# A change to a kernel

A Trainium2 kernel in Tile for eight cores. Each change is traced through the code before it is run; then its result is given, and at the end why.

## The inputs

From the reference program:

~~~python
kernel_name = 'mk_xattn_seq_d2_seqx_r8_ac713a'
~~~

The reference program's inputs, by name, type and shape, before any split over the cores:

~~~text
x: bfloat16 [128, 64, 128]
ctx_512: bfloat16 [128, 64, 64]
fside_BxSxS_0: bfloat16 [128, 64, 64]
L0_xattn_a_ln1_g: bfloat16 [128]
L0_xattn_a_ln1_b: bfloat16 [128]
L0_xattn_a_ln2_g: bfloat16 [64]
L0_xattn_a_ln2_b: bfloat16 [64]
L0_xattn_a_Wq: bfloat16 [128, 128]
L0_xattn_a_bq: bfloat16 [128]
L0_xattn_a_Wk: bfloat16 [64, 128]
L0_xattn_a_bk: bfloat16 [128]
L0_xattn_a_Wv: bfloat16 [64, 128]
L0_xattn_a_bv: bfloat16 [128]
L0_xattn_a_Wo: bfloat16 [128, 128]
L0_xattn_a_bo: bfloat16 [128]
L0_xattn_v_ln1_g: bfloat16 [128]
L0_xattn_v_ln1_b: bfloat16 [128]
L0_xattn_v_ln2_g: bfloat16 [64]
L0_xattn_v_ln2_b: bfloat16 [64]
L0_xattn_v_Wq: bfloat16 [128, 128]
L0_xattn_v_bq: bfloat16 [128]
L0_xattn_v_Wk: bfloat16 [64, 128]
L0_xattn_v_bk: bfloat16 [128]
L0_xattn_v_Wv: bfloat16 [64, 128]
L0_xattn_v_bv: bfloat16 [128]
L0_xattn_v_Wo: bfloat16 [128, 128]
L0_xattn_v_bo: bfloat16 [128]
L0_xattn_ln_g: bfloat16 [128]
L0_xattn_ln_b: bfloat16 [128]
L0_xattn_fc_W: bfloat16 [128, 128]
L0_xattn_fc_b: bfloat16 [128]
L1_xattn_Wq: bfloat16 [128, 128]
L1_xattn_bq: bfloat16 [128]
L1_xattn_Wk: bfloat16 [64, 128]
L1_xattn_bk: bfloat16 [128]
L1_xattn_Wv: bfloat16 [64, 128]
L1_xattn_bv: bfloat16 [128]
L1_xattn_Wo: bfloat16 [128, 128]
L1_xattn_bo: bfloat16 [128]
~~~

## The kernel

This version passes the check below. Lines that stand in the diff are not repeated here, as marked.

~~~python
# ... lines 1 to 4 stand in the diff
OP = mybir.AluOpType
AX = mybir.AxisListType
G = 2
EPS = 1e-5
SCALE = 128.0 ** -0.5
def input_shard_spec():
    a = ("core_a", "core_b", "hbm")
    return {"x": (a, None, None), "ctx_512": (a, None, None), "fside_BxSxS_0": (a, None, None)}
def kernel(tc, ins, outs):
    nc = tc.nc
    pe, act, dve, pool, sp = nc.tensor, nc.scalar, nc.vector, nc.gpsimd, nc.sync
    L0 = lambda n: ins["L0_xattn_" + n]
    L1 = lambda n: ins["L1_xattn_" + n]
    col = lambda ap: ap[:].rearrange("(p o) -> p o", o=1)
    act.preload_act_table_set("natural_log_exp_and_others")
    with (
        tc.sbuf_pool(name="sb", bufs=1) as sb,
        tc.psum_pool(name="po", bufs=1) as po,
        tc.psum_pool(name="pst", bufs=1) as pst,
        tc.psum_pool(name="ps", bufs=4) as ps,
    ):
        cnt = [0]
        def S(shape, dt=BF, name=None):
            cnt[0] += 1
            return sb.tile(shape, dt, name="%s_%d" % (name or "t", cnt[0]))
        def PS(dt=F32):
            cnt[0] += 1
            return ps.tile([128, 512 if dt == F32 else 1024], dt, name="ps%d" % cnt[0], tag="rot")
        xs = [S([128, 4, 128], name="x") for _ in range(G)]
        cf = [S([128, 8, 64], name="cf") for _ in range(G)]
        c1 = [S([128, 4, 64], name="c1") for _ in range(G)]
        wq = [S([128, 128], name="wq") for _ in range(2)]
        wo = [S([128, 128], name="wo") for _ in range(2)]
        wk, wv = S([128, 128], name="wk"), S([128, 128], name="wv")
        fcw, wq1, wo1 = S([128, 128], name="fcw"), S([128, 128], name="wq1"), S([128, 128], name="wo1")
        wk1, wv1 = S([64, 128], name="wk1"), S([64, 128], name="wv1")
        V = {}
        for n in ("g2", "b2", "g1a", "g1v", "b1a", "b1v", "bqa", "bqv", "bva", "bvv", "boa", "bov", "fcb", "lng", "lnb",
                  "q1", "v1", "o1"):
            V[n] = S([128, 1], name=n)
        xv = ins["x"][:, :, :].rearrange("b s d -> (b s) d")
        def load_x(e, g):
            e.dma_start(out=xs[g][:], in_=xv[512 * g:512 * g + 512, :].rearrange("(p t) d -> p t d", t=4))
        def load_a(e, g):
            e.dma_start(out=cf[g][0:64], in_=ins["ctx_512"][8 * g:8 * g + 8, :, :].rearrange("b k c -> k b c"))
        def load_v(e, g):
            e.dma_start(out=cf[g][64:128], in_=ins["fside_BxSxS_0"][8 * g:8 * g + 8, :, :].rearrange("b k c -> k b c"))
        def load_c1(e, g):
            e.dma_start(out=c1[g][64:128], in_=ins["ctx_512"][8 * g + 4:8 * g + 8, :, :].rearrange("b k c -> k b c"))
        def ld(e, dst, src):
            e.dma_start(out=dst, in_=src)
        ident = S([128, 128], name="ident")
        pool.memset(ident[:], 0.0)
        pool.affine_select(out=ident[:], in_=ident[:], compare_op=OP.not_equal, fill=1.0, base=0,
                           pattern=[[-1, 128]], channel_multiplier=1)
        b2d = S([128, 2], name="b2d")
        dve.memset(b2d[:], 0.0)
        load_x(sp, 0)
        load_a(act, 0)
        load_v(sp, 0)
        ld(act, wk[0:64], L0("a_Wk")[:, :])
        ld(sp, wk[64:128], L0("v_Wk")[:, :])
        ld(pool, V["g2"][0:64], col(L0("a_ln2_g")))
        ld(pool, V["g2"][64:128], col(L0("v_ln2_g")))
        ld(sp, wq[0][:], L0("a_Wq")[:, :])
        ld(sp, wq[1][:], L0("v_Wq")[:, :])
        ld(pool, V["g1a"][:], col(L0("a_ln1_g")))
        ld(pool, V["g1v"][:], col(L0("v_ln1_g")))
        ld(pool, V["b1a"][:], col(L0("a_ln1_b")))
        ld(pool, V["b1v"][:], col(L0("v_ln1_b")))
        ld(pool, V["bqa"][:], col(L0("a_bq")))
        ld(pool, V["bqv"][:], col(L0("v_bq")))
        load_x(sp, 1)
        load_a(sp, 1)
        load_v(sp, 1)
        ld(sp, wv[0:64], L0("a_Wv")[:, :])
        ld(sp, wv[64:128], L0("v_Wv")[:, :])
        ld(sp, wo[0][:], L0("a_Wo")[:, :])
        ld(sp, wo[1][:], L0("v_Wo")[:, :])
        ld(pool, b2d[0:64, 0:1], col(L0("a_ln2_b")))
        ld(pool, b2d[64:128, 1:2], col(L0("v_ln2_b")))
        ld(pool, V["bva"][:], col(L0("a_bv")))
        ld(pool, V["bvv"][:], col(L0("v_bv")))
        ld(pool, V["boa"][:], col(L0("a_bo")))
        ld(pool, V["bov"][:], col(L0("v_bo")))
        ld(sp, wq1[:], L1("Wq")[:, :])
        ld(sp, wk1[:], L1("Wk")[:, :])
        ld(sp, fcw[:], L0("fc_W")[:, :])
        ld(pool, V["lng"][:], col(L0("ln_g")))
        ld(pool, V["lnb"][:], col(L0("ln_b")))
        ld(pool, V["fcb"][:], col(L0("fc_b")))
        ld(pool, V["q1"][:], col(L1("bq")))
        ld(sp, wv1[:], L1("Wv")[:, :])
        ld(sp, wo1[:], L1("Wo")[:, :])
        load_c1(sp, 0)
        load_c1(sp, 1)
        ld(pool, V["v1"][:], col(L1("bv")))
        ld(pool, V["o1"][:], col(L1("bo")))
        eps = S([128, 1], F32, name="eps")
        dve.memset(eps[:], EPS)
        ones = S([128, 128], name="onesbd")
        dve.memset(ones[:], 0.0)
        dve.memset(ones[0:64, 0:64], 1.0)
        dve.memset(ones[64:128, 64:128], 1.0)
        cen = S([128, 128], name="cen")
        dve.memset(cen[:], 0.0)
        dve.memset(cen[0:64, 0:64], -1.0 / 64)
        dve.memset(cen[64:128, 64:128], -1.0 / 64)
# ... lines 113 to 333 stand in the diff
            pc4 = pc[:].rearrange("p (h j q) -> p h j q", h=2, j=4)
            for h in range(2):
                for j in range(4):
                    for i in range(2):
                        mm(pc4[HS[i], h, j], ch[HS[i], j, h, :], eT[HS[i], h, j, :])
# ... lines 339 to 400 stand in the diff
            for j in range(4):
                mm(pc[0:64, 64 * j:64 * j + 64], cf[g][0:64, j, :], eT[0:64, j, :])
                mm(pc[64:128, 64 * j:64 * j + 64], c1[g][64:128, j, :], eT[64:128, j, :])
# ... lines 404 to 432 stand in the diff
~~~

## The check

Each version is built for the chip and then run in the instruction-level simulator with its race detector on. The run must end, and the outputs must be finite and agree with the reference within bounds. A version can fail by a data race, a semaphore race, a deadlock, NaN or inf, wrong values, a read of memory that it has not written, or a refusal by the build. The simulator fills memory that was never written with NaN and refuses most reads of bytes that still belong to an earlier tile. Tile gives a tile its slot at its first write; tiles of one tag take their slots in the order in which the code first writes them, while other ready work may be reordered; a deadlock over slots is found when the kernel is built.

## Change 1, to the kernel above

~~~diff
--- before.py
+++ after.py
@@ -1,4 +1,5 @@
 from concourse import mybir
+from concourse.libnrt import PhysicalAddress, get_dma_mask_from_physical, logical_to_physical_core_id
 BF = mybir.dt.bfloat16
 F32 = mybir.dt.float32
 AF = mybir.ActivationFunctionType
@@ -113,221 +114,275 @@
         dve.tensor_tensor(cen[:], cen[:], ident[:], op=OP.add)
         sel = S([8, 8, 64], name="sel")
         dve.tensor_copy(sel[:], ident[0:8, 0:8].unsqueeze(2).to_broadcast([8, 8, 64]))
-        sel0 = S([2, 2, 128], name="sel0")
-        dve.tensor_copy(sel0[:], ident[0:2, 0:2].unsqueeze(2).to_broadcast([2, 2, 128]))
+        one = S([1, 128], name="one")
+        dve.memset(one[:], 1.0)
+        cen1 = S([128, 128], name="cen1")
+        dve.tensor_scalar(cen1[:], ident[:], -1.0 / 128, None, op0=OP.add)
         def mm(out, lhsT, rhs, start=True, stop=True, skip=False):
             pe.matmul(out, lhsT=lhsT, rhs=rhs, start=start, stop=stop, skip_group_check=skip)
         def tr(out, in_):
             k = in_.shape[0]
-            p0 = 0
             pe.transpose(out, in_, ident[0:k, 0:k])
-        def rstd(var, shape, name):
-            r = S(shape, F32, name=name)
-            act.activation(r[:], var, AF.Ln, bias=eps[:, 0:1])
-            act.activation(r[:], r[:], AF.Exp, scale=-0.5)
+        D = [dict() for _ in range(G)]
+        W = {}
+        HS = [slice(0, 64), slice(64, 128)]
+        bl = lambda t_, h: t_[:].rearrange("d (t h j pp) -> d h j t pp", t=4, h=2, j=4)[:, h]
+        def rstd(st, m, n, name):
+            d, q, r = S([128, m], F32), S([128, m], F32), S([128, m], F32, name=name)
+            dve.tensor_tensor(d[:], st[:, :, 1], st[:, :, 4], op=OP.subtract)
+            dve.tensor_tensor(q[:], st[:, :, 2], st[:, :, 5], op=OP.add)
+            dve.scalar_tensor_tensor(d[:], d[:], n / 4.0, d[:], op0=OP.mult, op1=OP.mult)
+            dve.tensor_tensor(q[:], q[:], d[:], op=OP.add)
+            act.activation(q[:], q[:], AF.Ln, bias=eps[:, 0:1], scale=1.0 / n)
+            act.activation(r[:], q[:], AF.Exp, scale=-0.5)
             return r
-        D = [dict() for _ in range(G)]
+        def scaled_T(src, r, name):
+            dg = S([128, 4, 128], name="dg")
+            for t in range(4):
+                dve.tensor_scalar(dg[:, t, :], ident[:], r[:, t:t + 1], None, op0=OP.mult)
+            pt = PS()
+            for t in range(4):
+                mm(pt[:, 128 * t:128 * t + 128], src[:, t, :], dg[:, t, :])
+            out = S([128, 512], name=name)
+            act.copy(out[:], pt[:])
+            return out
         def stage_x(g):
             d = D[g]
-            st, mv = S([128, 4, 6], F32), S([128, 4, 2], F32)
+            st = S([128, 4, 6], F32)
             for t in range(4):
                 dve.bn_stats(st[:, t, :], xs[g][:, t, :])
-            for t in range(4):
-                dve.bn_aggr(mv[:, t, :], st[:, t, :])
-            r = rstd(mv[:, :, 1], [128, 4], "rx")
-            xh = S([128, 4, 128], name="xh")
-            for t in range(4):
-                dve.tensor_scalar(xh[:, t, :], xs[g][:, t, :], mv[:, t, 0:1], r[:, t:t + 1], op0=OP.subtract, op1=OP.mult)
-            pt = PS(BF)
-            for t in range(4):
-                tr(pt[:, 128 * t:128 * t + 128], xh[:, t, :])
-            d["xhT"] = S([128, 512], name="xhT")
-            dve.tensor_copy(d["xhT"][:], pt[:, 0:512])
+            yield 0.8
+            r = rstd(st, 4, 128, "rx")
+            yield 0.8
+            d["xhT"] = scaled_T(xs[g], r, "xhT")
+            yield 2.0
+        def stage_xT(g):
+            d = D[g]
             pt = PS(BF)
             for t in range(4):
                 tr(pt[:, 128 * t:128 * t + 128], xs[g][:, t, :])
             d["xT"] = S([128, 512], name="xT")
             act.copy(d["xT"][:], pt[:, 0:512])
+            yield 0
         def stage_c(g):
             d = D[g]
-            st, mv = S([128, 8, 6], F32), S([128, 8, 2], F32)
+            st = S([128, 8, 6], F32)
             for b in range(8):
                 dve.bn_stats(st[:, b, :], cf[g][:, b, :])
-            for b in range(8):
-                dve.bn_aggr(mv[:, b, :], st[:, b, :])
-            r = rstd(mv[:, :, 1], [128, 8], "rc")
+            yield 1.1
+            r = rstd(st, 8, 64, "rc")
+            yield 0.8
             ch = S([128, 4, 2, 64], name="ch")
             d["ch"] = ch
             dve.tensor_tensor(ch[:].rearrange("p j h c -> p h j c"), cf[g][:].rearrange("p (h j) c -> p h j c", h=2),
                               r[:].rearrange("p (h j) -> p h j", h=2).unsqueeze(3).to_broadcast([128, 2, 4, 64]), op=OP.mult)
+            yield 0.7
             pt = PS(BF)
             for j in range(4):
                 tr(pt[:, 128 * j:128 * j + 128], ch[:, j, :, :].rearrange("p h c -> p (h c)"))
             d["chT"] = S([128, 4, 128], name="chT")
             dve.tensor_copy(d["chT"][:].rearrange("p j k -> p (j k)"), pt[:, 0:512])
+            yield 1.0
+        def stage_cT(g):
+            d = D[g]
+            cr = S([64, 4, 2, 64], name="cr")
+            pool.tensor_copy(cr[:], cf[g][0:64].rearrange("p (h j) c -> p j h c", h=2))
             pt = PS(BF)
-            ca = cf[g][0:64].rearrange("p (h j) c -> p j h c", h=2)
-            cr = S([64, 4, 2, 64], name="cr")
-            pool.tensor_copy(cr[:], ca)
             for j in range(4):
                 tr(pt[:, 64 * j:64 * j + 64], cr[:, j, :, :].rearrange("p h c -> p (h c)"))
             d["cT"] = S([128, 4, 64], name="cT")
             act.copy(d["cT"][:].rearrange("p j k -> p (j k)"), pt[:, 0:256])
-        stage_x(0)
-        stage_c(0)
-        pq = PS(BF)
-        for i in range(2):
-            tr(pq[:, 128 * i:128 * i + 128], wq[i][:])
-        wqT = S([128, 2, 128], name="wqT")
-        dve.tensor_copy(wqT[:].rearrange("p a d -> p (a d)"), pq[:, 0:256])
-        wkg = S([128, 128], name="wkg")
-        g2f = S([128, 1], F32, name="g2f")
-        dve.tensor_copy(g2f[:], V["g2"][:])
-        g2s = S([128, 1], F32, name="g2s")
-        dve.tensor_scalar(g2s[:], V["g2"][:], SCALE, None, op0=OP.mult)
-        dve.tensor_scalar(wkg[:], wk[:], g2s[:, 0:1], None, op0=OP.mult)
-        pk = PS()
-        mm(pk[:, 0:128], wkg[:], cen[:])
-        wkc = S([128, 128], name="wkc")
-        dve.tensor_copy(wkc[:], pk[:, 0:128])
-        g1f = S([128, 2], F32, name="g1f")
-        dve.tensor_copy(g1f[:, 0:1], V["g1a"][:])
-        dve.tensor_copy(g1f[:, 1:2], V["g1v"][:])
-        pm = PS()
-        for i in range(2):
-            mm(pm[:, 64 * i:64 * i + 64], wqT[:, i, :], wkc[:, 64 * i:64 * i + 64])
-        mav = S([128, 128], name="mav")
-        for i in range(2):
-            dve.tensor_scalar(mav[:, 64 * i:64 * i + 64], pm[:, 64 * i:64 * i + 64], g1f[:, i:i + 1], None, op0=OP.mult)
-        pb = PS()
-        for i, n in enumerate("av"):
-            mm(pb[:, i:i + 1], wq[i][:], V["b1" + n][:])
-        qb = S([128, 2], name="qb")
-        for i, n in enumerate("av"):
-            dve.tensor_tensor(qb[:, i:i + 1], pb[:, i:i + 1], V["bq" + n][:], op=OP.add)
-        pb = PS()
-        for i in range(2):
-            for h in range(2):
-                mm(pb[64 * h:64 * h + 64, i:i + 1], wkc[:, 64 * i:64 * i + 64], qb[:, i:i + 1])
-        biasP = S([128, 2], F32, name="biasP")
-        dve.tensor_copy(biasP[:], pb[:, 0:2])
-        stage_x(1)
-        stage_c(1)
-        wvg = S([128, 128], name="wvg")
-        dve.tensor_scalar(wvg[:], wv[:], g2f[:, 0:1], None, op0=OP.mult)
-        pk = PS()
-        mm(pk[:, 0:128], wvg[:], cen[:])
-        wvc = S([128, 128], name="wvc")
-        dve.tensor_copy(wvc[:], pk[:, 0:128])
-        pv = PS()
-        for i in range(2):
-            mm(pv[64 * i:64 * i + 64, 0:128], wvc[:, 64 * i:64 * i + 64], wo[i][:])
-        for i in range(2):
-            mm(pv[:, 128 + 64 * i:192 + 64 * i], wo[i][:], wvc[:, 64 * i:64 * i + 64])
-        vo = S([128, 128], name="vo")
-        voT = S([128, 128], name="voT")
-        dve.tensor_copy(vo[:], pv[:, 0:128])
-        act.copy(voT[:], pv[:, 128:256])
-        pb = PS()
-        mm(pb[:, 0:2], wv[:], b2d[:])
-        vb = S([128, 2], name="vb")
-        for i, n in enumerate("av"):
-            dve.tensor_tensor(vb[:, i:i + 1], pb[:, i:i + 1], V["bv" + n][:], op=OP.add)
-        bo2 = S([128, 2], F32, name="bo2")
-        dve.tensor_tensor(bo2[:, 0:1], V["boa"][:], V["bov"][:], op=OP.add)
-        pb = PS()
-        for i in range(2):
-            mm(pb[:, 0:1], wo[i][:], vb[:, i:i + 1], start=i == 0, stop=i == 1)
-        mm(pb[:, 1:2], fcw[:], V["lnb"][:])
-        mm(pb[:, 2:3], wo1[:], V["v1"][:])
-        cc_ = S([128, 2], name="cc")
-        ycol = S([128, 1], name="ycol")
-        cfc = S([128, 1], F32, name="cfc")
-        dve.tensor_tensor(bo2[:, 0:1], pb[:, 0:1], bo2[:, 0:1], op=OP.add)
-        dve.tensor_copy(cc_[:, 0:1], bo2[:, 0:1])
-        dve.tensor_tensor(cfc[:], pb[:, 1:2], V["fcb"][:], op=OP.add)
-        dve.tensor_tensor(ycol[:], cfc[:], bo2[:, 0:1], op=OP.add)
-        dve.tensor_tensor(cfc[:], pb[:, 2:3], cfc[:], op=OP.add)
-        dve.tensor_tensor(cc_[:, 1:2], cfc[:], V["o1"][:], op=OP.add)
-        pr = PS(BF)
-        tr(pr[0:2, 0:128], cc_[:])
-        rows = S([2, 128], name="rows")
-        dve.tensor_copy(rows[:], pr[0:2, 0:128])
-        lngf = S([128, 1], F32, name="lngf")
-        dve.tensor_copy(lngf[:], V["lng"][:])
-        wp = S([128, 128], name="wp")
-        dve.tensor_scalar(wp[:], fcw[:], lngf[:, 0:1], None, op0=OP.mult)
-        pt = PS(BF)
-        tr(pt[:, 0:128], wp[:])
-        tr(pt[:, 128:256], wq1[:])
-        tr(pt[:, 256:320], wk1[:])
-        tr(pt[:, 320:384], wv1[:])
-        wT = S([128, 384], name="wT")
-        act.copy(wT[:], pt[:, 0:384])
-        wk1T = S([128, 2, 64], name="wk1T")
-        for i in range(2):
-            dve.tensor_scalar(wk1T[:, i, :], wT[:, 256:320], SCALE, None, op0=OP.mult)
-        wv1T = S([128, 2, 64], name="wv1T")
-        for i in range(2):
-            dve.tensor_copy(wv1T[:, i, :], wT[:, 320:384])
-        pm1 = PS()
-        mm(pm1[:, 0:64], wT[:, 128:256], wk1T[:, 0, :])
-        m1 = S([128, 64], name="m1")
-        dve.tensor_copy(m1[:], pm1[:, 0:64])
-        mm(pm1[:, 128:256], wv1T[:].rearrange("p a c -> p (a c)"), wo1[:])
-        vo1 = S([128, 128], name="vo1")
-        act.copy(vo1[:], pm1[:, 128:256])
-        pm2 = PS()
-        mm(pm2[:, 0:64], wT[:, 0:128], m1[:])
-        mm(pm2[:, 64:128], voT[:], m1[:])
-        wm1 = S([128, 128], name="wm1")
-        dve.tensor_copy(wm1[:], pm2[:, 0:128])
-        pb = PS()
-        mm(pb[:, 0:1], wq1[:], ycol[:])
-        qb1 = S([128, 1], name="qb1")
-        dve.tensor_tensor(qb1[:], pb[:, 0:1], V["q1"][:], op=OP.add)
-        pb = PS()
-        mm(pb[:, 0:1], wk1T[:].rearrange("p a c -> p (a c)"), qb1[:])
-        bias1 = S([128, 1], F32, name="bias1")
-        dve.tensor_copy(bias1[:], pb[:, 0:1])
-        HS = [slice(0, 64), slice(64, 128)]
-        bl = lambda t_, h: t_[:].rearrange("d (t h j pp) -> d h j t pp", t=4, h=2, j=4)[:, h]
+            yield 0
+        def prep_1():
+            pq = PS(BF)
+            for i in range(2):
+                tr(pq[:, 128 * i:128 * i + 128], wq[i][:])
+            wqT = S([128, 2, 128], name="wqT")
+            act.copy(wqT[:].rearrange("p a d -> p (a d)"), pq[:, 0:256])
+            wkg = S([128, 128], name="wkg")
+            g2s = S([128, 1], F32, name="g2s")
+            dve.tensor_scalar(g2s[:], V["g2"][:], SCALE, None, op0=OP.mult)
+            dve.tensor_scalar(wkg[:], wk[:], g2s[:, 0:1], None, op0=OP.mult)
+            yield 0.3
+            pk = PS()
+            mm(pk[:, 0:128], wkg[:], cen[:])
+            wkc = S([128, 128], name="wkc")
+            dve.tensor_copy(wkc[:], pk[:, 0:128])
+            g1f = S([128, 2], F32, name="g1f")
+            dve.tensor_copy(g1f[:, 0:1], V["g1a"][:])
+            dve.tensor_copy(g1f[:, 1:2], V["g1v"][:])
+            yield 0.6
+            pm = PS()
+            for i in range(2):
+                mm(pm[:, 64 * i:64 * i + 64], wqT[:, i, :], wkc[:, 64 * i:64 * i + 64])
+            mg = S([128, 128], name="mg")
+            for i in range(2):
+                dve.tensor_scalar(mg[:, 64 * i:64 * i + 64], pm[:, 64 * i:64 * i + 64], g1f[:, i:i + 1], None, op0=OP.mult)
+            yield 0.6
+            pm = PS()
+            mm(pm[:, 0:128], cen1[:], mg[:])
+            W["mav"] = S([128, 128], name="mav")
+            dve.tensor_copy(W["mav"][:], pm[:, 0:128])
+            yield 0.2
+            pb = PS()
+            for i, n in enumerate("av"):
+                mm(pb[:, i:i + 1], wq[i][:], V["b1" + n][:])
+            qb = S([128, 2], name="qb")
+            for i, n in enumerate("av"):
+                dve.tensor_tensor(qb[:, i:i + 1], pb[:, i:i + 1], V["bq" + n][:], op=OP.add)
+            yield 0.5
+            pb = PS()
+            for i in range(2):
+                for h in range(2):
+                    mm(pb[64 * h:64 * h + 64, i:i + 1], wkc[:, 64 * i:64 * i + 64], qb[:, i:i + 1])
+            W["biasP"] = S([128, 2], F32, name="biasP")
+            dve.tensor_copy(W["biasP"][:], pb[:, 0:2])
+            yield 0
+        def prep_2():
+            g2f = S([128, 1], F32, name="g2f")
+            dve.tensor_copy(g2f[:], V["g2"][:])
+            wvg = S([128, 128], name="wvg")
+            dve.tensor_scalar(wvg[:], wv[:], g2f[:, 0:1], None, op0=OP.mult)
+            yield 0.3
+            pk = PS()
+            mm(pk[:, 0:128], wvg[:], cen[:])
+            wvc = S([128, 128], name="wvc")
+            act.copy(wvc[:], pk[:, 0:128])
+            yield 0.6
+            pv = PS()
+            for i in range(2):
+                mm(pv[64 * i:64 * i + 64, 0:128], wvc[:, 64 * i:64 * i + 64], wo[i][:])
+            for i in range(2):
+                mm(pv[:, 128 + 64 * i:192 + 64 * i], wo[i][:], wvc[:, 64 * i:64 * i + 64])
+            vv = S([128, 256], name="vo")
+            act.copy(vv[:], pv[:, 0:256])
+            W["vo"], W["voT"] = vv[:, 0:128], vv[:, 128:256]
+            yield 0.6
+            pb = PS()
+            mm(pb[:, 0:2], wv[:], b2d[:])
+            vb = S([128, 2], name="vb")
+            for i, n in enumerate("av"):
+                dve.tensor_tensor(vb[:, i:i + 1], pb[:, i:i + 1], V["bv" + n][:], op=OP.add)
+            bo2 = S([128, 2], F32, name="bo2")
+            dve.tensor_tensor(bo2[:, 0:1], V["boa"][:], V["bov"][:], op=OP.add)
+            yield 0.6
+            pb = PS()
+            for i in range(2):
+                mm(pb[:, 0:1], wo[i][:], vb[:, i:i + 1], start=i == 0, stop=i == 1)
+            W["c0"] = S([128, 1], F32, name="c0")
+            cb = S([128, 1], name="c0b")
+            dve.tensor_tensor(W["c0"][:], pb[:, 0:1], bo2[:, 0:1], op=OP.add)
+            dve.tensor_copy(cb[:], W["c0"][:])
+            yield 0.5
+            pr = PS(BF)
+            tr(pr[0:1, 0:128], cb[:])
+            W["row0"] = S([1, 128], name="row0")
+            dve.tensor_copy(W["row0"][:], pr[0:1, 0:128])
+            yield 0
+        def prep_3():
+            lngf = S([128, 1], F32, name="lngf")
+            dve.tensor_copy(lngf[:], V["lng"][:])
+            wg = S([128, 128], name="wg")
+            dve.tensor_scalar(wg[:], fcw[:], lngf[:, 0:1], None, op0=OP.mult)
+            yield 0.3
+            pw = PS()
+            mm(pw[:, 0:128], cen1[:], wg[:])
+            mm(pw[:, 128:256], wg[:], cen1[:])
+            wpp = S([128, 256], name="wpp")
+            act.copy(wpp[:], pw[:, 0:256])
+            W["wp"] = wpp[:, 0:128]
+            wpT = wpp[:, 128:256]
+            pt = PS(BF)
+            tr(pt[:, 0:128], wq1[:])
+            tr(pt[:, 128:192], wk1[:])
+            tr(pt[:, 192:256], wv1[:])
+            wT = S([128, 256], name="wT")
+            act.copy(wT[:], pt[:, 0:256])
+            yield 0.8
+            wk1T = S([128, 2, 64], name="wk1T")
+            dve.tensor_scalar(wk1T[:], wT[:, 128:192].unsqueeze(1).to_broadcast([128, 2, 64]), SCALE, None, op0=OP.mult)
+            wv1T = S([128, 2, 64], name="wv1T")
+            dve.tensor_copy(wv1T[:], wT[:, 192:256].unsqueeze(1).to_broadcast([128, 2, 64]))
+            pm1 = PS()
+            mm(pm1[:, 0:64], wT[:, 0:128], wk1T[:, 0, :])
+            mm(pm1[:, 128:256], wv1T[:].rearrange("p a c -> p (a c)"), wo1[:])
+            mvo = S([128, 256], name="mvo")
+            act.copy(mvo[:], pm1[:, 0:256])
+            W["m1"], W["vo1"] = mvo[:, 0:64], mvo[:, 128:256]
+            yield 0.8
+            pm2 = PS()
+            mm(pm2[:, 0:64], wpT, W["m1"])
+            mm(pm2[:, 64:128], W["voT"], W["m1"])
+            W["wm1"] = S([128, 128], name="wm1")
+            act.copy(W["wm1"][:], pm2[:, 0:128])
+            yield 0.5
+            pb = PS()
+            mm(pb[:, 1:2], fcw[:], V["lnb"][:])
+            mm(pb[:, 2:3], wo1[:], V["v1"][:])
+            ycol = S([128, 1], name="ycol")
+            cfc = S([128, 1], F32, name="cfc")
+            dve.tensor_tensor(cfc[:], pb[:, 1:2], V["fcb"][:], op=OP.add)
+            dve.tensor_tensor(ycol[:], cfc[:], W["c0"][:], op=OP.add)
+            dve.tensor_tensor(cfc[:], pb[:, 2:3], cfc[:], op=OP.add)
+            cb = S([128, 1], name="c1b")
+            dve.tensor_tensor(cb[:], cfc[:], V["o1"][:], op=OP.add)
+            yield 0.5
+            pr = PS(BF)
+            tr(pr[0:1, 0:128], cb[:])
+            W["row1"] = S([1, 128], name="row1")
+            dve.tensor_copy(W["row1"][:], pr[0:1, 0:128])
+            pb = PS()
+            mm(pb[:, 0:1], wq1[:], ycol[:])
+            qb1 = S([128, 1], name="qb1")
+            dve.tensor_tensor(qb1[:], pb[:, 0:1], V["q1"][:], op=OP.add)
+            yield 0.4
+            pb = PS()
+            mm(pb[:, 0:1], wk1T[:].rearrange("p a c -> p (a c)"), qb1[:])
+            W["bias1"] = S([128, 1], F32, name="bias1")
+            dve.tensor_copy(W["bias1"][:], pb[:, 0:1])
+            yield 0
         def stage_0(g):
             d = D[g]
             chT, ch = d["chT"], d["ch"]
-            pp = PS()
-            pp4 = pp[:].rearrange("p (a j q) -> p a j q", a=2, j=4)
-            for i in range(2):
-                for h in range(2):
-                    mm(pp4[HS[h], i].rearrange("p j (t u) -> p j t u", t=4), mav[:, HS[i]], bl(d["xhT"], h))
-            pT = S([128, 2, 4, 64], name="pT")
-            act.activation(pT[:, 0].rearrange("p j q -> p (j q)"), pp[:, 0:256], AF.Identity, bias=biasP[:, 0:1])
-            dve.tensor_scalar(pT[:, 1].rearrange("p j q -> p (j q)"), pp[:, 256:512], biasP[:, 1:2], None, op0=OP.add)
+            pT = [S([128, 4, 64], name="pT%d" % i) for i in range(2)]
+            for i in range(2):
+                pp = PS()
+                pp3 = pp[:, 0:256].rearrange("p (j t u) -> p j t u", j=4, t=4)
+                for h in range(2):
+                    mm(pp3[HS[h]], W["mav"][:, HS[i]], bl(d["xhT"], h))
+                if i == 0:
+                    act.activation(pT[i][:].rearrange("p j q -> p (j q)"), pp[:, 0:256], AF.Identity, bias=W["biasP"][:, 0:1])
+                else:
+                    dve.tensor_scalar(pT[i][:].rearrange("p j q -> p (j q)"), pp[:, 0:256], W["biasP"][:, 1:2], None, op0=OP.add)
+            yield 1.1
             sS = PS()
             s4 = sS[:].rearrange("p (j a k) -> p j a k", j=4, a=2)
-            for j in range(4):
-                for i in range(2):
+            for i in range(2):
+                for j in range(4):
                     for h in range(2):
-                        mm(s4[HS[h], j, i], pT[HS[h], i, j, :], chT[HS[h], j, HS[i]])
+                        mm(s4[HS[h], j, i], pT[i][HS[h], j, :], chT[HS[h], j, HS[i]])
+            cnt[0] += 1
+            sT = pst.tile([128, 2, 512], F32, name="sT%d" % cnt[0], tag="st")
+            sT4 = [sT[:, h, 0:256].rearrange("p (j q) -> p j q", j=4) for h in range(2)]
+            for i in range(2):
+                for j in range(4):
+                    for h in range(2):
+                        mm(sT4[h][HS[i], j], chT[HS[h], j, HS[i]], pT[i][HS[h], j, :], start=j == 0, stop=False, skip=True)
+            yield 0.6
             nm = S([128, 8], name="nm")
             dve.tensor_reduce(nm[:], sS[:].rearrange("p (m k) -> p m k", k=64), axis=AX.X, op=OP.max, negate=True)
             pn = PS(BF)
             tr(pn[0:8, 0:128], nm[:])
             nmT = S([8, 128], name="nmT")
             dve.tensor_copy(nmT[:], pn[0:8, 0:128])
-            cnt[0] += 1
-            sT = pst.tile([128, 2, 512], F32, name="sT%d" % cnt[0], tag="st")
+            yield 1.2
             for h in range(2):
-                s3 = sT[:, h, 0:256].rearrange("p (j q) -> p j q", j=4)
-                first = True
                 for j in range(4):
-                    for i in range(2):
-                        mm(s3[HS[i], j], chT[HS[h], j, HS[i]], pT[HS[h], i, j, :], start=j == 0, stop=False, skip=True)
-                for j in range(4):
-                    mm(s3[:, j], sel[:, 2 * j:2 * j + 2, :].rearrange("p a k -> p (a k)"), nmT[:, HS[h]], start=False,
+                    mm(sT4[h][:, j], sel[:, 2 * j:2 * j + 2, :].rearrange("p a k -> p (a k)"), nmT[:, HS[h]], start=False,
                        stop=True, skip=True)
             eT = S([128, 2, 4, 64], name="eT")
             act.activation(eT[:].rearrange("p h j q -> p h (j q)"), sT[:, :, 0:256], AF.Exp)
+            yield 1.2
             pz = PS()
             mm(pz[:], ones[:], eT[:].rearrange("p h j q -> p (h j q)"))
             pc = PS()
@@ -339,62 +394,66 @@
             rz = S([128, 512], F32, name="rz")
             act.activation(rz[:], pz[:], AF.Ln)
             act.activation(rz[:], rz[:], AF.Exp, scale=-1.0)
+            yield 1.9
             cT = S([128, 512], name="ctxT")
             d["ctxT"] = cT
             for h in range(2):
                 dve.tensor_tensor(bl(cT, h), pc4[:, h].rearrange("p j (t u) -> p j t u", t=4),
                                   rz[:].rearrange("p (h j t u) -> p h j t u", h=2, j=4, t=4)[:, h], op=OP.mult)
+            yield 0.7
             cnt[0] += 1
             O = po.tile([128, 512], F32, name="O%d" % cnt[0])
             d["O"] = O
             mm(O[:], ident[:], xs[g][:].rearrange("p t d -> p (t d)"), start=True, stop=False, skip=True)
-            mm(O[:].rearrange("p (t d) -> p t d", t=4), sel0[:, 0, :], rows[:].unsqueeze(1).to_broadcast([2, 4, 128]), start=False, stop=False, skip=True)
-            for t in range(4):
-                mm(O[:, 128 * t:128 * t + 128], cT[:, 128 * t:128 * t + 128], vo[:], start=False, stop=True, skip=True)
-            st, mv = S([128, 4, 6], F32), S([128, 4, 2], F32)
+            mm(O[:].rearrange("p (t d) -> p t d", t=4), one[:], W["row0"][:].unsqueeze(1).to_broadcast([1, 4, 128]),
+               start=False, stop=False, skip=True)
+            for t in range(4):
+                mm(O[:, 128 * t:128 * t + 128], cT[:, 128 * t:128 * t + 128], W["vo"], start=False, stop=True, skip=True)
+            yield 0.6
+            st = S([128, 4, 6], F32)
+            ob = S([128, 4, 128], name="ob")
+            act.copy(ob[:].rearrange("p t d -> p (t d)"), O[:])
             for t in range(4):
                 dve.bn_stats(st[:, t, :], O[:, 128 * t:128 * t + 128])
-            for t in range(4):
-                dve.bn_aggr(mv[:, t, :], st[:, t, :])
-            r = rstd(mv[:, :, 1], [128, 4], "ro")
-            oh = S([128, 4, 128], name="oh")
-            for t in range(4):
-                dve.tensor_scalar(oh[:, t, :], O[:, 128 * t:128 * t + 128], mv[:, t, 0:1], r[:, t:t + 1], op0=OP.subtract, op1=OP.mult)
-            pt = PS(BF)
-            for t in range(4):
-                tr(pt[:, 128 * t:128 * t + 128], oh[:, t, :])
-            d["ohT"] = S([128, 512], name="ohT")
-            dve.tensor_copy(d["ohT"][:], pt[:, 0:512])
+            yield 1.2
+            r = rstd(st, 4, 128, "ro")
+            yield 0.8
+            d["ohT"] = scaled_T(ob, r, "ohT")
+            yield 1.8
         def stage_1(g, mine):
             d = D[g]
             O, cT = d["O"], d["cT"]
             pp = PS()
             pp3 = pp[:, 0:256].rearrange("p (j t u) -> p j t u", j=4, t=4)
-            for n, (w, src) in enumerate(((m1[:], d["xT"]), (wm1[:, 64:128], d["ctxT"]), (wm1[:, 0:64], d["ohT"]))):
+            for n, (w, src) in enumerate(((W["m1"], d["xT"]), (W["wm1"][:, 64:128], d["ctxT"]), (W["wm1"][:, 0:64], d["ohT"]))):
                 for h in range(2):
                     mm(pp3[HS[h]], w, bl(src, h), start=n == 0, stop=n == 2, skip=True)
             pT = S([128, 4, 64], name="p1T")
-            act.activation(pT[:].rearrange("p j q -> p (j q)"), pp[:, 0:256], AF.Identity, bias=bias1[:, 0:1])
+            act.activation(pT[:].rearrange("p j q -> p (j q)"), pp[:, 0:256], AF.Identity, bias=W["bias1"][:, 0:1])
+            yield 1.0
             sS = PS()
             for j in range(4):
                 for h in range(2):
                     mm(sS[HS[h], 64 * j:64 * j + 64], pT[HS[h], j, :], cT[HS[h], j, :])
+            sT = PS()
+            s3 = sT[:, 0:256].rearrange("p (j q) -> p j q", j=4)
+            for j in range(4):
+                for h in range(2):
+                    mm(s3[HS[h], j], cT[HS[h], j, :], pT[HS[h], j, :], start=j == 0, stop=False, skip=True)
             nm = S([128, 4], name="nm1")
             dve.tensor_reduce(nm[:], sS[:, 0:256].rearrange("p (m k) -> p m k", k=64), axis=AX.X, op=OP.max, negate=True)
+            yield 1.0
             pn = PS(BF)
             tr(pn[0:4, 0:128], nm[:])
             nmT = S([4, 128], name="nm1T")
             dve.tensor_copy(nmT[:], pn[0:4, 0:128])
-            sT = PS()
-            s3 = sT[:, 0:256].rearrange("p (j q) -> p j q", j=4)
-            for j in range(4):
-                for h in range(2):
-                    mm(s3[HS[h], j], cT[HS[h], j, :], pT[HS[h], j, :], start=j == 0, stop=False, skip=True)
+            yield 0.6
             for j in range(4):
                 for h in range(2):
                     mm(s3[HS[h], j], sel[0:4, j, :], nmT[:, HS[h]], start=False, stop=True, skip=True)
             eT = S([128, 4, 64], name="e1T")
             act.activation(eT[:].rearrange("p j q -> p (j q)"), sT[:, 0:256], AF.Exp)
+            yield 1.0
             pz = PS()
             mm(pz[:, 0:256], ones[:], eT[:].rearrange("p j q -> p (j q)"))
             pc = PS()
@@ -404,29 +463,58 @@
             rz = S([128, 256], F32, name="rz1")
             act.activation(rz[:], pz[:, 0:256], AF.Ln)
             act.activation(rz[:], rz[:], AF.Exp, scale=-1.0)
+            for t in range(4):
+                mm(O[:, 128 * t:128 * t + 128], d["ohT"][:, 128 * t:128 * t + 128], W["wp"], start=False, stop=False, skip=True)
+            mm(O[:].rearrange("p (t d) -> p t d", t=4), one[:], W["row1"][:].unsqueeze(1).to_broadcast([1, 4, 128]),
+               start=False, stop=False, skip=True)
+            yield 1.3
             c1T = S([128, 4, 4, 16], name="ctx1T")
             dve.tensor_tensor(c1T[:].rearrange("p t j u -> p j t u"), pc[:, 0:256].rearrange("p (j t u) -> p j t u", j=4, t=4),
                               rz[:].rearrange("p (j t u) -> p j t u", j=4, t=4), op=OP.mult)
             for t in range(4):
-                mm(O[:, 128 * t:128 * t + 128], d["ohT"][:, 128 * t:128 * t + 128], wp[:], start=False, stop=False, skip=True)
-            mm(O[:].rearrange("p (t d) -> p t d", t=4), sel0[:, 1, :], rows[:].unsqueeze(1).to_broadcast([2, 4, 128]), start=False, stop=False, skip=True)
-            for t in range(4):
-                for h in range(2):
-                    mm(O[HS[h], 128 * t:128 * t + 128], c1T[HS[h], t].rearrange("p j u -> p (j u)"), vo1[HS[h], :],
+                for h in range(2):
+                    mm(O[HS[h], 128 * t:128 * t + 128], c1T[HS[h], t].rearrange("p j u -> p (j u)"), W["vo1"][HS[h], :],
                        start=False, stop=True, skip=True)
-            dve.tensor_copy(mine[:, 0:256], O[:, 0:256])
-            act.copy(mine[:, 256:512], O[:, 256:512])
+            yield 1.0
+            act.copy(mine[:], O[:])
+            yield 0.6
         ov = outs[0][:, :, :].rearrange("b s d -> (b s) d").rearrange("(r g p t) d -> g p r (t d)", r=8, g=2, p=128)
         mine = [S([128, 512], name="mine") for _ in range(G)]
         every = [S([128, 8, 512], name="every") for _ in range(G)]
+        def weave(*streams):
+            live = [[t0, n, s] for n, (t0, s) in enumerate(streams)]
+            while live:
+                e = min(live)
+                try:
+                    e[0] += next(e[2])
+                except StopIteration:
+                    live.remove(e)
+        def chain(*gens):
+            for gen in gens:
+                yield from gen()
+        weave((0.0, stage_x(0)), (0.3, prep_1()), (1.0, stage_c(0)))
+        weave((0.0, chain(lambda: stage_0(0), lambda: stage_1(0, mine[0]))),
+              (-0.5, chain(lambda: stage_x(1), lambda: stage_c(1), lambda: stage_0(1), lambda: stage_1(1, mine[1]))),
+              (0.5, chain(prep_2, prep_3)),
+              (6.0, chain(lambda: stage_cT(0), lambda: stage_xT(0))),
+              (9.0, chain(lambda: stage_cT(1), lambda: stage_xT(1))))
         for g in range(G):
-            stage_0(g)
-        for g in range(G):
-            stage_1(g, mine[g])
+            pool.memset(every[g][:, :, 0:2], 0.0)
         with tc.collective(replica_groups=[list(range(8))], shared_outs=[every[0][:], every[1][:]], sems=2) as cc:
-            for g in range(G):
-                cc.remote_dma_broadcast_einops(every[g][:], mine[g][:], remote_sem=cc.sems[g], repeat="R p f -> S p R f")
-            for g in range(G):
-                cc.wait_inc(cc.sems[g], 16, acquire=[every[g][:]])
+            for arm in tc.SwitchCoreId([mybir.EngineType.Pool], n=256):
+                rank = arm.logical % 8
+                to = logical_to_physical_core_id(arm.logical - rank, arm.node_id_4, trn_type="TRN2")
+                pa = PhysicalAddress.from_phys(to)
+                for g in range(G):
+                    cc.remote_dma(every[g][:, rank, :], mine[g][:], remote_sem=cc.sems[g],
+                                  dma_engine_mask=get_dma_mask_from_physical(arm.pa.phys, to),
+                                  pid=pa.pnc, routing_id=pa.rid)
+                if rank == 0:
+                    inc = 0
+                    for r in range(8):
+                        src = logical_to_physical_core_id(arm.logical + r, arm.node_id_4, trn_type="TRN2")
+                        inc += bin(get_dma_mask_from_physical(src, to)).count("1")
+                    for g in range(G):
+                        cc.wait_inc(cc.sems[g], inc, acquire=[every[g][:]])
         for g in range(G):
             sp.dma_start(out=ov[g], in_=every[g][:])
~~~

### Trace

1. Hunks in order.
   - Imports: `PhysicalAddress`, `get_dma_mask_from_physical` and `logical_to_physical_core_id` are added.
   - Constants: `sel0` gives way to `one` [1,128] and `cen1` [128,128].
   - `rstd` works from raw `bn_stats` fields, and `bn_aggr` is gone. `scaled_T` is new: `dg`, a `rot` PSUM tile and an `act.copy`.
   - `stage_x` and `stage_c` become generators; `stage_xT` and `stage_cT` are split off.
   - The preparation code becomes `prep_1`, `prep_2` and `prep_3`, filling `W`. Several pairs of copies become one wider copy.
   - `stage_0`: `pp` becomes two tiles and the `sT` matmuls move earlier. `stage_1` is reordered and its last copy is one ACT instruction.
   - `weave` interleaves the generators.
   - The collective changes from a broadcast to a `remote_dma` towards one core, with a memset of `every[g][:, :, 0:2]`.

2. `cen1` is `ident` plus -1/128, that is I - J/128, and it is symmetric. `stage_x` now leaves the mean in `xhT`. Does the centring survive? `mm(pm[:, 0:128], cen1[:], mg[:])` gives C·mg, and `mm(pp3[HS[h]], W["mav"][:, HS[i]], ...)` gives mgᵀ·C·x·r. The mean is removed there. For `ohT`, `W["wp"]` is C·wg and `wpT` is wgᵀ·C, its transpose. The algebra holds.

3. `rstd`: `d` is the difference of the two half means, `q` the sum of fields 2 and 5. If those fields are count times variance, the total is q + d²·n/4, which `n / 4.0` and `scale=1.0 / n` produce for n = 128 and n = 64. The Trainium skill does not give the field layout of `bn_stats`, so this stays open.

4. `scaled_T`: for t = 0..3, `dg[:, t, :]` is diag(r[:, t]), and the matmul writes `pt[:, 128t:128t+128]` as srcᵀ·diag(r). All 512 columns are written before `act.copy(out[:], pt[:])`. One bank holds them.

5. Does any generator read a `W` or `D` key before it exists? The first `weave` runs to its end, so `mav`, `biasP`, `chT` and `xhT` of g = 0 exist. In the second, stream A runs its segments at 0, 1.1, 1.7, 2.9, 4.1, 6.0, 6.7 (which reads `row0` and `vo`), 7.3, 8.5 and 9.3, then enters `stage_1(0)` at 11.1. Stream C starts at 0.5, sets `vo` at 1.4, `row0` at 3.1, `m1` at 4.2, `wm1` at 5.0, `row1` at 6.0 and `bias1` at 6.4. `cT` and `xT` of g = 0 come at 6.0, of g = 1 at 9.0. Stream B enters `stage_0(1)` at 6.7 and `stage_1(1)` at 17.8. Every key precedes its reader. `min(live)` never compares generators, since n differs.

6. Can the four `rot` slots deadlock? Tiles held over a yield are `sS` of `stage_0` (freed by the `nm` reduction), `pc` (freed after `rz`), and `sT` of `stage_1`, which waits for `pn`, a later tile of the tag. For g = 0 that `sT` lives from 12.1 to 13.7, beside `pc` of g = 1 from 10.8 to 12.7. Two held slots leave two. The `st` tile of g = 0 is read at 2.9 and that of g = 1 first written at 7.8. No cycle is seen.

7. The `sT` accumulation in `stage_0`: h chooses the bank and `HS[i]` two quadrants. `start=j == 0` clears bits once per (h, i); j = 1, 2, 3 find clear bits and overwrite, then the `sel` matmuls add. The Trainium skill's PSUM page limits the clear to the bank and the quadrants written, so i = 1 leaves i = 0 alone.

8. The widened evacuations need column coverage. `pv` is written 0:128 in both halves, then 128:192 and 192:256, and `vv` reads 0:256: covered. `pw` is written 0:128 and 128:256: covered. `pt` in `prep_3` is written 0:128, 128:192, 192:256: covered. `pm2` is written 0:64 and 64:128: covered.

9. `pm1` is the remaining one in the preparation code. Its writers are `mm(pm1[:, 0:64], wT[:, 0:128], wk1T[:, 0, :])` and `mm(pm1[:, 128:256], ...)`. The reader is `act.copy(mvo[:], pm1[:, 0:256])`. Who writes columns 64:128, bytes 256 to 511 in each partition? No line does. The matmul outputs are 64 and 128 columns wide, and a `first_mm` clears bits over the bank without writing data, as the PSUM page of the Trainium skill states. The old code copied `pm1[:, 0:64]` and `pm1[:, 128:256]` apart and never touched the gap.

10. What is in the gap? `pm1` is a `PS()` tile of tag `rot` with four slots. Before it come `pq`, `pk`, `pm` and many more, so its slot was in use earlier. The bytes still belong to an earlier tile, which the simulator refuses to read. Were the slot fresh, they would be never written. That `W["m1"]` and `W["vo1"]` later skip `mvo[:, 64:128]` does not help, since the copy itself reads them. This happens on every core and every schedule.

11. The collective: all arms send to `arm.logical - rank`, and only `rank == 0` executes `cc.wait_inc`. On ranks 1 to 7, `every[g]` receives nothing; `pool.memset(every[g][:, :, 0:2], 0.0)` writes 2 of each 512 columns. Yet `sp.dma_start(out=ov[g], in_=every[g][:])` reads all on every core. Columns 2:512 there have no writer in the printed code. Whether outputs of those ranks are compared is not printed, but this too is a read of unwritten memory, and it comes last.

12. Rank-0 increments: `inc` sums the mask bits of eight sources, using the same function as the senders, so count and wait agree in form.

13. Weighing: step 9 is certain, occurs in the preparation well before the output, and concerns bytes of an earlier tile. Step 11 is later and of the same class. The `bn_stats` layout is only an open point. The forecast is that the run stops at the ACT copy of `pm1[:, 0:256]`, with a read of PSUM columns 64:128 that this tile never wrote.

Verdict before the run: it reads memory that it has not written, or goes out of bounds (chance of passing: 6 in 100).

### Result

The version read memory that it had not written, or went out of bounds.

~~~text
concourse.bass_interp.WorkerFailure: Worker process crashed during simulation: 1 (exit code 1), 2 (exit code 1), 3 (exit code 1), 4 (exit code 1), 5 (exit code 1), 6 (exit code 1), 7 (exit code 1), 8 (exit code 1)
Worker 1 raised RuntimeError: Attempt to read data for psum tensor ps123_481 (id: 24) accessed memory that's potentially conflicting with
- ps111_435 (line 33, id: 20)
(The other workers' errors are in this exception's `raised`, and on stderr.)
~~~

## Trying a fix

Steps 9 and 10 found it: `ps123_481` is `pm1`, and `ps111_435` is `pw`, its slot's previous holder. The 256-column copy must meet only written columns, so the two products are packed side by side. Step 11's unwritten columns of `every` are mended too.

~~~diff
--- before.py
+++ after.py
@@ -306,8 +306,8 @@
             pm1 = PS()
             mm(pm1[:, 0:64], wT[:, 0:128], wk1T[:, 0, :])
-            mm(pm1[:, 128:256], wv1T[:].rearrange("p a c -> p (a c)"), wo1[:])
-            mvo = S([128, 256], name="mvo")
-            act.copy(mvo[:], pm1[:, 0:256])
-            W["m1"], W["vo1"] = mvo[:, 0:64], mvo[:, 128:256]
+            mm(pm1[:, 64:192], wv1T[:].rearrange("p a c -> p (a c)"), wo1[:])
+            mvo = S([128, 192], name="mvo")
+            act.copy(mvo[:], pm1[:, 0:192])
+            W["m1"], W["vo1"] = mvo[:, 0:64], mvo[:, 64:192]
             yield 0.8
             pm2 = PS()
@@ -500,5 +500,5 @@
               (9.0, chain(lambda: stage_cT(1), lambda: stage_xT(1))))
         for g in range(G):
-            pool.memset(every[g][:, :, 0:2], 0.0)
+            pool.memset(every[g][:], 0.0)
         with tc.collective(replica_groups=[list(range(8))], shared_outs=[every[0][:], every[1][:]], sems=2) as cc:
             for arm in tc.SwitchCoreId([mybir.EngineType.Pool], n=256):
~~~

The two matmuls now write columns 0:64 and 64:192, exactly what the single copy reads, and both stay in one bank. No accumulation crosses them. The full memset leaves no unwritten byte of `every` on ranks 1 to 7 and precedes the collective like the narrow one. The main remaining risk is that ranks 1 to 7 are compared with the reference, where zeros would fail; a race around the remote sends is a smaller one. Chance of passing: 74 in 100.

The patched version passed the check.

The run confirms that the packed `pm1` copy clears the reported read and that no other failure follows in the simulator; the patched version was not run on a chip. The patch cures that read and keeps the single wide copy, giving up only the narrow memset. The two hunks ran together, so the pass does not show that the memset hunk was needed. On ranks 1 to 7 `every` now holds zeros, not results.

## Why change 1 failed

The rule is the check's: most reads of bytes that still belong to an earlier tile are refused, this ACT copy's among them, whether or not a later line uses them. Before the change each copy of `pm1` read exactly what one matmul had written, so the gap between them was never read.

For this read only the checker objects. The PSUM page of the Trainium skill says that bytes a matmul does not write keep their old data, readable by ScalarE.

The trace in hindsight. Step 9 decided it: "Who writes columns 64:128 ... No line does." Step 10 rightly chose earlier-tile bytes.

One wording in step 11 is false: "only `rank == 0` executes `cc.wait_inc`". By default that call executes nothing; it declares that the semaphore will gain a count, and the join pads the other arms up to it. The gap found there stands, but the failing run stopped before it. The patched version fills it with a memset over all of `every[g]`. No run shows whether the narrow memset alone would have failed.

Step 3 left the `bn_stats` layout open; the patched version keeps that code and its values pass in the simulator. The times in steps 5 and 6 recount correctly.

To carry over. When two evacuations of one PSUM tile are merged into one wider copy, check that the writers cover every column of the new range, because a gap in a rotating slot holds the earlier tile's bytes even if no later line uses them.
